# Start-up staging of the eight selected tables, depth of the one-hot ring, and placement of the half-width selection in the DLRM tower kernel

A Trainium2 kernel in raw Bass, reviewed for correctness before it was run.

## The reference

~~~python
import numpy as np
import jax
import jax.numpy as jnp
def _softmax(x, axis=-1):
    return jax.nn.softmax(x, axis=axis)
def _gelu(x):
    return jax.nn.gelu(x, approximate=True)
def _silu(x):
    return jax.nn.silu(x)
def _sigmoid(x):
    return jax.nn.sigmoid(x)
def _layernorm(x, axis=-1, eps=1e-05):
    m = jnp.mean(x, axis=axis, keepdims=True)
    v = jnp.var(x, axis=axis, keepdims=True)
    return (x - m) / jnp.sqrt(v + eps)
def _scatter_add(tgt, idx, src, axis=0):
    return tgt.at[idx].add(src)
def _segment_sum(src, seg, n):
    return jax.ops.segment_sum(src, seg, n)
kernel_name = 'mk_dlrm_tower_d1_rec_r8_c2ff87'
def setup_inputs(seed: int=0):
    np.random.seed(seed)
    _w = jnp.asarray
    def _rec_inputs():
        import jax
        import jax.numpy as jnp
        _tk = jax.random.key(seed)
        dense_ctx = jax.random.normal(jax.random.fold_in(_tk, 190), (2048, 16), jnp.float32)
        ids = jnp.stack([jax.random.randint(jax.random.fold_in(_tk, 200 + f), (2048,), 0, v, jnp.int32) for f, v in enumerate([125000, 12500, 1250, 1250, 12500, 12500, 12500, 1250, 1250, 12500, 1250, 1250, 1250, 12500, 1000, 12500, 1250, 12500, 1000, 1250, 1000, 1250, 1000, 1000, 1250, 1250, 1000])], axis=1)
        tbl_0 = 0.05 * jax.random.normal(jax.random.fold_in(_tk, 500 + 0), (125000, 128), jnp.float32)
        tbl_1 = 0.05 * jax.random.normal(jax.random.fold_in(_tk, 500 + 1), (12500, 128), jnp.float32)
        tbl_2 = 0.05 * jax.random.normal(jax.random.fold_in(_tk, 500 + 2), (1250, 128), jnp.float32)
        tbl_3 = 0.05 * jax.random.normal(jax.random.fold_in(_tk, 500 + 3), (1250, 128), jnp.float32)
        tbl_4 = 0.05 * jax.random.normal(jax.random.fold_in(_tk, 500 + 4), (12500, 128), jnp.float32)
        tbl_5 = 0.05 * jax.random.normal(jax.random.fold_in(_tk, 500 + 5), (12500, 128), jnp.float32)
        tbl_6 = 0.05 * jax.random.normal(jax.random.fold_in(_tk, 500 + 6), (12500, 128), jnp.float32)
        tbl_7 = 0.05 * jax.random.normal(jax.random.fold_in(_tk, 500 + 7), (1250, 128), jnp.float32)
        tbl_8 = 0.05 * jax.random.normal(jax.random.fold_in(_tk, 500 + 8), (1250, 128), jnp.float32)
        tbl_9 = 0.05 * jax.random.normal(jax.random.fold_in(_tk, 500 + 9), (12500, 128), jnp.float32)
        tbl_10 = 0.05 * jax.random.normal(jax.random.fold_in(_tk, 500 + 10), (1250, 128), jnp.float32)
        tbl_11 = 0.05 * jax.random.normal(jax.random.fold_in(_tk, 500 + 11), (1250, 128), jnp.float32)
        tbl_12 = 0.05 * jax.random.normal(jax.random.fold_in(_tk, 500 + 12), (1250, 128), jnp.float32)
        tbl_13 = 0.05 * jax.random.normal(jax.random.fold_in(_tk, 500 + 13), (12500, 128), jnp.float32)
        tbl_14 = 0.05 * jax.random.normal(jax.random.fold_in(_tk, 500 + 14), (1000, 128), jnp.float32)
        tbl_15 = 0.05 * jax.random.normal(jax.random.fold_in(_tk, 500 + 15), (12500, 128), jnp.float32)
        tbl_16 = 0.05 * jax.random.normal(jax.random.fold_in(_tk, 500 + 16), (1250, 128), jnp.float32)
        tbl_17 = 0.05 * jax.random.normal(jax.random.fold_in(_tk, 500 + 17), (12500, 128), jnp.float32)
        tbl_18 = 0.05 * jax.random.normal(jax.random.fold_in(_tk, 500 + 18), (1000, 128), jnp.float32)
        tbl_19 = 0.05 * jax.random.normal(jax.random.fold_in(_tk, 500 + 19), (1250, 128), jnp.float32)
        tbl_20 = 0.05 * jax.random.normal(jax.random.fold_in(_tk, 500 + 20), (1000, 128), jnp.float32)
        tbl_21 = 0.05 * jax.random.normal(jax.random.fold_in(_tk, 500 + 21), (1250, 128), jnp.float32)
        tbl_22 = 0.05 * jax.random.normal(jax.random.fold_in(_tk, 500 + 22), (1000, 128), jnp.float32)
        tbl_23 = 0.05 * jax.random.normal(jax.random.fold_in(_tk, 500 + 23), (1000, 128), jnp.float32)
        tbl_24 = 0.05 * jax.random.normal(jax.random.fold_in(_tk, 500 + 24), (1250, 128), jnp.float32)
        tbl_25 = 0.05 * jax.random.normal(jax.random.fold_in(_tk, 500 + 25), (1250, 128), jnp.float32)
        tbl_26 = 0.05 * jax.random.normal(jax.random.fold_in(_tk, 500 + 26), (1000, 128), jnp.float32)
        _rk = jax.random.fold_in(_tk, 7)
        W_top1 = 0.0521996 * jax.random.normal(jax.random.fold_in(_tk, 801), (367, 512), jnp.float32)
        W_top2 = 0.0441942 * jax.random.normal(jax.random.fold_in(_tk, 802), (512, 256), jnp.float32)
        W_top3 = 0.0625 * jax.random.normal(jax.random.fold_in(_tk, 803), (256, 1), jnp.float32)
        b_top1 = jnp.zeros((512,), jnp.float32)
        b_top2 = jnp.zeros((256,), jnp.float32)
        return (dense_ctx, ids, tbl_0, tbl_1, tbl_2, tbl_3, tbl_4, tbl_5, tbl_6, tbl_7, tbl_8, tbl_9, tbl_10, tbl_11, tbl_12, tbl_13, tbl_14, tbl_15, tbl_16, tbl_17, tbl_18, tbl_19, tbl_20, tbl_21, tbl_22, tbl_23, tbl_24, tbl_25, tbl_26, W_top1, b_top1, W_top2, b_top2, W_top3)
    dense_ctx, ids, tbl_0, tbl_1, tbl_2, tbl_3, tbl_4, tbl_5, tbl_6, tbl_7, tbl_8, tbl_9, tbl_10, tbl_11, tbl_12, tbl_13, tbl_14, tbl_15, tbl_16, tbl_17, tbl_18, tbl_19, tbl_20, tbl_21, tbl_22, tbl_23, tbl_24, tbl_25, tbl_26, W_top1, b_top1, W_top2, b_top2, W_top3 = _rec_inputs()
    def _L0_rec_setup():
        import jax, jax.numpy as jnp
        import numpy as np
        B, F, D = (2048, 27, 128)
        _TRIL_I, _TRIL_J = np.tril_indices(F, k=-1)
        key = jax.random.key(seed)
        features = jax.random.normal(key, (B, F, D), dtype=jnp.float32)
        return {'features': features}
    _L0_rec_all = _L0_rec_setup()
    _L0_rec_in = {k: v for k, v in _L0_rec_all.items() if k in ()}
    del _L0_rec_all
    return {'dense_ctx': dense_ctx, 'ids': ids, 'tbl_0': tbl_0, 'tbl_1': tbl_1, 'tbl_2': tbl_2, 'tbl_3': tbl_3, 'tbl_4': tbl_4, 'tbl_5': tbl_5, 'tbl_6': tbl_6, 'tbl_7': tbl_7, 'tbl_8': tbl_8, 'tbl_9': tbl_9, 'tbl_10': tbl_10, 'tbl_11': tbl_11, 'tbl_12': tbl_12, 'tbl_13': tbl_13, 'tbl_14': tbl_14, 'tbl_15': tbl_15, 'tbl_16': tbl_16, 'tbl_17': tbl_17, 'tbl_18': tbl_18, 'tbl_19': tbl_19, 'tbl_20': tbl_20, 'tbl_21': tbl_21, 'tbl_22': tbl_22, 'tbl_23': tbl_23, 'tbl_24': tbl_24, 'tbl_25': tbl_25, 'tbl_26': tbl_26, 'W_top1': W_top1, 'b_top1': b_top1, 'W_top2': W_top2, 'b_top2': b_top2, 'W_top3': W_top3}
def reference(dense_ctx, ids, tbl_0, tbl_1, tbl_2, tbl_3, tbl_4, tbl_5, tbl_6, tbl_7, tbl_8, tbl_9, tbl_10, tbl_11, tbl_12, tbl_13, tbl_14, tbl_15, tbl_16, tbl_17, tbl_18, tbl_19, tbl_20, tbl_21, tbl_22, tbl_23, tbl_24, tbl_25, tbl_26, W_top1, b_top1, W_top2, b_top2, W_top3):
    import jax
    import jax.numpy as jnp
    def _L0_rec_ref(features):
        import jax, jax.numpy as jnp
        import numpy as np
        B, F, D = (2048, 27, 128)
        _TRIL_I, _TRIL_J = np.tril_indices(F, k=-1)
        xactions = jnp.einsum('bfd,bgd->bfg', features, features)
        activations = xactions[:, _TRIL_I, _TRIL_J]
        return activations
    e = jnp.stack([tbl_0[ids[:, 0]], tbl_1[ids[:, 1]], tbl_2[ids[:, 2]], tbl_3[ids[:, 3]], tbl_4[ids[:, 4]], tbl_5[ids[:, 5]], tbl_6[ids[:, 6]], tbl_7[ids[:, 7]], tbl_8[ids[:, 8]], tbl_9[ids[:, 9]], tbl_10[ids[:, 10]], tbl_11[ids[:, 11]], tbl_12[ids[:, 12]], tbl_13[ids[:, 13]], tbl_14[ids[:, 14]], tbl_15[ids[:, 15]], tbl_16[ids[:, 16]], tbl_17[ids[:, 17]], tbl_18[ids[:, 18]], tbl_19[ids[:, 19]], tbl_20[ids[:, 20]], tbl_21[ids[:, 21]], tbl_22[ids[:, 22]], tbl_23[ids[:, 23]], tbl_24[ids[:, 24]], tbl_25[ids[:, 25]], tbl_26[ids[:, 26]]], axis=1)
    z = _L0_rec_ref(e)
    z = z.reshape(z.shape[0], -1)
    h = jnp.concatenate([z, dense_ctx], axis=1)
    h = jnp.maximum(h @ W_top1 + b_top1, 0.0)
    h = jnp.maximum(h @ W_top2 + b_top2, 0.0)
    y = h @ W_top3
    return y
_drawn_inputs = setup_inputs
def setup_inputs(seed=0):
    import zlib
    import numpy as np
    out = dict(_drawn_inputs(seed))
    spreads = {'b_top1': (0.0, 0.1), 'b_top2': (0.0, 0.1)}
    factors = {}
    for name, (base, spread) in spreads.items():
        noise = np.random.default_rng([zlib.crc32(name.encode()), seed]).standard_normal(out[name].shape)
        drawn = base * np.exp(spread * noise) if base else spread * noise
        out[name] = jnp.asarray(drawn.astype(out[name].dtype))
    for name, factor in factors.items():
        out[name] = (out[name] * factor).astype(out[name].dtype)
    return out
~~~

## The kernel before

This version passed the check below.

~~~python
from contextlib import ExitStack
import numpy as np
import concourse.bass as bass
from concourse import mybir
F32 = mybir.dt.float32
F32R = mybir.dt.float32r
I32 = mybir.dt.int32
ALU = mybir.AluOpType
ACT = mybir.ActivationFunctionType
P = 128
BATCH = 2048
DIM = 128
NF = 27
ROWS = [125000, 12500, 1250, 1250, 12500, 12500, 12500, 1250, 1250, 12500, 1250, 1250, 1250, 12500,
        1000, 12500, 1250, 12500, 1000, 1250, 1000, 1250, 1000, 1000, 1250, 1250, 1000]
N_SELECTED = 8
SELECTED = sorted(range(NF), key=lambda f: ROWS[f])[:N_SELECTED]
SHARED = SELECTED[-1]
GATHERED = [f for f in range(NF) if f not in SELECTED] + [SHARED]
NG = len(GATHERED)
ORDER = GATHERED + SELECTED[:-1]
TILE = 128
TILES = 2
CHUNK = TILE * TILES
CHUNKS = BATCH // CHUNK
RP = 125
BLOCKS = [ROWS[f] // RP for f in SELECTED]
BLOCK_AT = [sum(BLOCKS[:i]) for i in range(N_SELECTED)]
WIDTH = [CHUNK] * (N_SELECTED - 1) + [TILE]
SELECTED_SLOT = [NG + i for i in range(N_SELECTED - 1)] + [NG - 1]
SET = 5
SETS = [(i, b, min(SET * CHUNK // WIDTH[i], n - b)) for i, n in enumerate(BLOCKS)
        for b in range(0, n, SET * CHUNK // WIDTH[i])]
NS = len(SETS)
SET_RING = 5
AHEAD = min(4, SET_RING)
STAGES = 5
SLOT = 32
QUAD = 4
MS = SLOT * (QUAD - 1) + NF
GROUP = 32
GROUPS = TILE // GROUP
TURNS = [[(s, min(4, n - s)) for s in range(0, n, 4)] for n in (NG, NG - 1)]
NT = len(TURNS[0])
PAIRS = NF * (NF - 1) // 2
PACKED = PAIRS + NF // 2
DENSE = 16
H1, H2 = 512, 256
N1, N2 = H1 // P, H2 // P
CONTRACT = PACKED + DENSE
KC = -(-CONTRACT // P)
DENSE_AT = PACKED % P
FIRST_HALF = [step for step in [("select", 0), ("select", 1), ("turn", 0), ("select", 2), ("turn", 1), ("select", 3),
              ("turn", 2), ("select", 4), ("turn", 3), ("select", 5), ("turn", 4), ("select", 6), ("select", 7), ("select", 8)]
              if step[0] == "turn" or step[1] < N_SELECTED]
SECOND_HALF = [("layer2", 2), ("turn", 0), ("product", 0), ("layer3", 2), ("product", 1), ("turn", 1),
               ("product", 2), ("turn", 2), ("layer1", 0), ("turn", 3), ("product", 3), ("turn", 4), ("layer1", 1),
               ("product", 4), ("product", 5), ("product", 6), ("product", 7)]
LAST_HALF = [("layer2", 2), ("product", 0), ("layer3", 2), ("product", 1), ("turn", 0), ("product", 2),
             ("turn", 1), ("product", 3), ("turn", 2), ("layer1", 0), ("turn", 3), ("turn", 4), ("product", 4),
             ("product", 5), ("product", 6), ("product", 7), ("layer1", 1), ("last1", 0), ("layer2", 1),
             ("last2", 0), ("layer3", 1), ("last3", 0), ("last1", 1), ("last2", 1), ("last3", 1)]
assert NT <= 5 and NS % SET_RING == 0 and all(ROWS[f] % RP == 0 for f in SELECTED)
assert len(TURNS[0]) == len(TURNS[1]) and N1 + N2 <= N_SELECTED and N1 == 4
def packing():
    runs, left = [], list(range(0, NF - 1, 2))
    for c in range(KC):
        room = size = P if c < KC - 1 else DENSE_AT
        for g in list(left):
            if 2 * (NF - 1 - g) <= room:
                runs.append((g, NF - 1 - g, c, size - room))
                room -= 2 * (NF - 1 - g)
                left.remove(g)
    assert not left
    return runs
RUNS = packing()
POOL_RUNS = [run for n, run in enumerate(RUNS) if n % 8 in (1, 4, 7)]
SYNC_RUNS = [run for run in RUNS if run not in POOL_RUNS]
REPACK = 16 * (len(RUNS) + 1)
def second_half(k):
    if not isinstance(k, int):
        return SECOND_HALF
    back = {"layer1": lambda i: 1, "layer2": lambda i: i, "layer3": lambda i: i}
    steps = LAST_HALF if k == CHUNKS - 1 else SECOND_HALF
    return [(kind, i) for kind, i in steps if kind not in back or back[kind](i) <= k]
def dlrm_program(nc, ids_gathered, ids_selected, tables, dense_t, w1, b1, w2, b2, w3, y):
    with ExitStack() as ctx:
        def sb(name, shape, dt=F32):
            return ctx.enter_context(nc.sbuf_tensor(name, shape, dt))
        def ps(name, shape):
            return ctx.enter_context(nc.psum_tensor(name, shape, F32))
        def sem(name):
            return ctx.enter_context(nc.semaphore(name))
        ids_all = sb("ids_all", [P, BATCH // P * NG], I32)
        ids_now = sb("ids_now", [P, TILES, NG], I32)
        gathered = sb("gathered", [P, TILES, NG, DIM])
        ids_rep = sb("ids_rep", [P, N_SELECTED, CHUNK], I32)
        table_hi = sb("table_hi", [RP, sum(BLOCKS), DIM], F32R)
        table_lo = sb("table_lo", [RP, sum(BLOCKS), DIM], F32R)
        row_id = sb("row_id", [RP, sum(BLOCKS)])
        one_hot = sb("one_hot", [RP, SET_RING, SET * CHUNK], F32R)
        feats = sb("feats", [P, CHUNK, SLOT])
        blocks = sb("blocks", [P, NF - 1, CHUNK])
        raw = blocks[:].rearrange("p g s -> p (g s)")
        packed = sb("packed", [P, KC, CHUNK])
        packed_last = sb("packed_last", [P, KC, CHUNK])
        w1_sb = sb("w1_sb", [P, KC, H1])
        w2_sb = sb("w2_sb", [P, N1, H2])
        w3_sb = sb("w3_sb", [P, N2])
        b1_sb = sb("b1_sb", [P, N1])
        b2_sb = sb("b2_sb", [P, N2])
        h1 = sb("h1", [P, N1, CHUNK])
        h2 = sb("h2", [P, N2, CHUNK])
        y_sb = sb("y_sb", [P, BATCH // TILE])
        ident = sb("ident", [P, P])
        ps_t = ps("ps_t", [P, 4, TILE])
        ps_s = ps("ps_s", [P, 2, 512])
        ps_g = ps("ps_g", [P, 2, 2, 512])
        ps_m = ps("ps_m", [P, 2, CHUNK])
        ps_last1 = [[ps_t[:, n, :] for n in range(N1)], [ps_g[:, n // 2, n % 2, 0:TILE] for n in range(N1)]]
        ps_last2 = [[ps_s[:, j, n * TILE:(n + 1) * TILE] for n in range(N2)] for j in range(TILES)]
        h_last = ids_rep[:].bitcast(F32)
        ids_loaded = sem("ids_loaded")
        ids_staged = sem("ids_staged")
        gathers_begun = sem("gathers_begun")
        rows_gathered = [[sem(f"rows_gathered{j}_{i}") for i in range(NT)] for j in range(TILES)]
        ids_rep_loaded = sem("ids_rep_loaded")
        raw_loaded = [sem(f"raw_loaded{i}") for i in range(STAGES)]
        weights_loaded = sem("weights_loaded")
        hi_made = sem("hi_made")
        lo_made = sem("lo_made")
        row_ids_made = sem("row_ids_made")
        ident_zeroed = sem("ident_zeroed")
        ident_made = sem("ident_made")
        pads_zeroed = sem("pads_zeroed")
        one_hot_made = sem("one_hot_made")
        one_hot_used = sem("one_hot_used")
        selected_copied = sem("selected_copied")
        turned = sem("turned")
        turned_copied = sem("turned_copied")
        products_made = sem("products_made")
        blocks_by_act = sem("blocks_by_act")
        blocks_by_dve = sem("blocks_by_dve")
        packed_ready = sem("packed_ready")
        last_by_sync = [[sem(f"last_by_sync{j}_{c}") for c in range(KC)] for j in range(TILES)]
        last_by_pool = [[sem(f"last_by_pool{j}_{c}") for c in range(KC)] for j in range(TILES)]
        l1_made = sem("l1_made")
        h1_made = sem("h1_made")
        l2_made = sem("l2_made")
        h2_made = sem("h2_made")
        l3_made = sem("l3_made")
        y_made = sem("y_made")
        y_stored = sem("y_stored")
        def at_least(eng, semaphore, value):
            if not isinstance(value, int) or value > 0:
                eng.wait_ge(semaphore, value)
        def pack_run(to, run, cols):
            g, n, c, p = run
            return (to[p:p + 2 * n, c, cols], blocks[g + 1:NF, g:g + 2, cols])
        block = ctx.enter_context(nc.Block())
        @block.sync
        def _(sp):
            def load_ids_rep(k):
                src = ids_selected[:, bass.ds(k * CHUNK, CHUNK)]
                sp.dma_start(ids_rep[:], src.partition_broadcast(P)).then_inc(ids_rep_loaded, 16)
            def pack(k):
                at_least(sp, l1_made, 2 * k)
                sp.dma_start(packed[DENSE_AT:DENSE_AT + DENSE, KC - 1, :],
                             dense_t[:, bass.ds(k * CHUNK, CHUNK)]).then_inc(packed_ready, 16)
                sp.wait_ge(blocks_by_act, TILES * GROUPS * (k + 1))
                sp.wait_ge(blocks_by_dve, TILES * GROUPS * (k + 1))
                for run in RUNS:
                    sp.dma_start(*pack_run(packed, run, slice(0, CHUNK))).then_inc(packed_ready, 16)
            sp.dma_start(ids_all[:], ids_gathered).then_inc(ids_loaded, 16)
            load_ids_rep(0)
            for i, f in enumerate(SELECTED):
                if i >= STAGES:
                    sp.wait_ge(lo_made, i - STAGES + 1)
                sp.dma_start(raw[0:RP, (i % STAGES) * max(BLOCKS) * DIM:][:, 0:BLOCKS[i] * DIM],
                             tables[f].rearrange("(p b) d -> p (b d)", p=RP)).then_inc(raw_loaded[i % STAGES], 16)
            for c in range(KC):
                n = min(P, CONTRACT - c * P)
                sp.dma_start(w1_sb[0:n, c, :], w1[c * P:c * P + n, :]).then_inc(weights_loaded, 16)
            sp.dma_start(w2_sb[:], w2.rearrange("(c p) n -> p c n", p=P)).then_inc(weights_loaded, 16)
            sp.dma_start(w3_sb[:], w3).then_inc(weights_loaded, 16)
            sp.dma_start(b1_sb[:], b1).then_inc(weights_loaded, 16)
            sp.dma_start(b2_sb[:], b2).then_inc(weights_loaded, 16)
            sp.wait_ge(one_hot_made, NS)
            load_ids_rep(1)
            pack(0)
            with sp.Fori(1, CHUNKS - 1) as k:
                sp.wait_ge(one_hot_made, NS * (k + 1))
                load_ids_rep(k + 1)
                pack(k)
            last = CHUNKS - 1
            for j in range(TILES):
                cols = slice(j * TILE, (j + 1) * TILE)
                sp.dma_start(packed_last[DENSE_AT:DENSE_AT + DENSE, KC - 1, cols],
                             dense_t[:, last * CHUNK + j * TILE:][:, 0:TILE]).then_inc(last_by_sync[j][KC - 1], 16)
                sp.wait_ge(blocks_by_act, TILES * GROUPS * last + GROUPS * (j + 1))
                sp.wait_ge(blocks_by_dve, TILES * GROUPS * last + GROUPS * (j + 1))
                for run in SYNC_RUNS:
                    sp.dma_start(*pack_run(packed_last, run, cols)).then_inc(last_by_sync[j][run[2]], 16)
            sp.wait_ge(y_made, 1 + CHUNKS - 1 + TILES)
            sp.dma_start(y, y_sb[:]).then_inc(y_stored, 16)
            sp.wait_ge(y_stored, 16)
        @block.gpsimd
        def _(pool):
            pool.memset(ident[:], 0.0).then_inc(ident_zeroed, 1)
            pool.wait_ge(ident_zeroed, 1)
            pool.affine_select(out=ident[:], in_=ident[:], compare_op=ALU.not_equal, fill=1.0, base=0,
                               pattern=[[-1, P]], channel_multiplier=1).then_inc(ident_made, 1)
            for at, n in zip(BLOCK_AT, BLOCKS):
                pool.iota(row_id[:, at:at + n], [[1, n]], base=0, channel_multiplier=n,
                          allow_small_or_imprecise_dtypes=True).then_inc(row_ids_made, 1)
            def gather(k):
                for j in range(TILES):
                    for i, (first, n) in enumerate(TURNS[j]):
                        pool.wait_ge(ids_staged, TILES * NT * k + NT * j + i + 1)
                        pool.sem_inc(gathers_begun)
                        for s in range(first, first + n):
                            pool.indirect_dma_start(
                                gathered[:, j, s, :], None, tables[GATHERED[s]],
                                bass.IndirectOffsetOnAxis(ids_now[:, j, s:s + 1], 0),
                            ).then_inc(rows_gathered[j][i], 16)
            gather(0)
            with pool.Fori(1, CHUNKS) as k:
                gather(k)
            for j in range(TILES):
                cols = slice(j * TILE, (j + 1) * TILE)
                pool.wait_ge(blocks_by_act, TILES * GROUPS * (CHUNKS - 1) + GROUPS * (j + 1))
                pool.wait_ge(blocks_by_dve, TILES * GROUPS * (CHUNKS - 1) + GROUPS * (j + 1))
                for run in POOL_RUNS:
                    pool.dma_start(*pack_run(packed_last, run, cols)).then_inc(last_by_pool[j][run[2]], 16)
        @block.tensor
        def _(pe):
            def select(k, i):
                if i == 0:
                    at_least(pe, selected_copied, N_SELECTED * k)
                elif i >= 2:
                    pe.wait_ge(selected_copied, N_SELECTED * k + i - 1)
                if isinstance(k, int):
                    pe.wait_ge(lo_made, i + 1)
                width = WIDTH[i]
                for at, (table, first, n) in enumerate(SETS):
                    if table != i:
                        continue
                    pe.wait_ge(one_hot_made, NS * k + at + 1)
                    for b in range(n):
                        rows, picks = BLOCK_AT[i] + first + b, one_hot[:, at % SET_RING, b * width:(b + 1) * width]
                        pe.matmul(ps_s[:, i % 2, 0:width], table_hi[:, rows, :], picks, start=(first + b == 0),
                                  stop=False)
                        mm = pe.matmul(ps_s[:, i % 2, 0:width], table_lo[:, rows, :], picks, start=False,
                                       stop=(first + b == BLOCKS[i] - 1))
                    mm.then_inc(one_hot_used, 1)
            def turn(k, j, i):
                first, n = TURNS[j][i]
                pe.wait_ge(rows_gathered[j][i], 16 * n * (k + 1))
                at_least(pe, turned_copied, TILES * NT * k + NT * j + i)
                for s in range(n):
                    mm = pe.transpose(ps_t[:, s, :], gathered[:, j, first + s, :], ident[:])
                mm.then_inc(turned, 1)
            def product(k, j, q):
                if q == 0:
                    pe.wait_ge(turned_copied, TILES * NT * k + NT * (j + 1))
                if q == 0 and j == 0:
                    pe.wait_ge(selected_copied, N_SELECTED * (k + 1))
                n = GROUPS * j + q
                at_least(pe, blocks_by_act, TILES * GROUPS * k + n - 1)
                at_least(pe, blocks_by_dve, TILES * GROUPS * k + n - 1)
                for u in range(GROUP // QUAD):
                    s0 = j * TILE + q * GROUP + u * QUAD
                    four = feats[:, s0:s0 + QUAD, :]
                    out = ps_g[0:MS, n % 2, u // 4, (u % 4) * QUAD * (NF - 1):(u % 4 + 1) * QUAD * (NF - 1)]
                    mm = pe.matmul(out, four.rearrange("p s f -> p (s f)")[:, 0:MS], four[:, :, 0:NF - 1],
                                   start=True, stop=True)
                mm.then_inc(products_made, 1)
            def layer1(m, half):
                if half == 0:
                    pe.wait_ge(packed_ready, REPACK * (m + 1))
                    pe.wait_ge(y_made, 1 + m)
                else:
                    pe.wait_ge(h1_made, N1 * m + N1 // 2)
                for n in range(2):
                    out = 2 * half + n
                    for c in range(KC):
                        kk = min(P, CONTRACT - c * P)
                        mm = pe.matmul(ps_m[:, n, :], w1_sb[0:kk, c, out * P:(out + 1) * P],
                                       packed[0:kk, c, :], start=(c == 0), stop=(c == KC - 1))
                mm.then_inc(l1_made, 1)
            def layer2(m):
                pe.wait_ge(h1_made, N1 * (m + 1))
                for n in range(N2):
                    for c in range(N1):
                        mm = pe.matmul(ps_m[:, n, :], w2_sb[:, c, n * P:(n + 1) * P], h1[:, c, :],
                                       start=(c == 0), stop=(c == N1 - 1))
                mm.then_inc(l2_made, 1)
            def layer3(m):
                pe.wait_ge(h2_made, N2 * (m + 1))
                for j in range(TILES):
                    for c in range(N2):
                        mm = pe.matmul(ps_m[:, 0, j:j + 1], h2[:, c, j * TILE:(j + 1) * TILE],
                                       w3_sb[:, c:c + 1], start=(c == 0), stop=(c == N2 - 1))
                mm.then_inc(l3_made, 1)
            def last1(j):
                if j == 0:
                    pe.wait_ge(turned_copied, TILES * NT * CHUNKS)
                    steps = [(n, c) for n in range(N1) for c in range(KC)]
                else:
                    pe.wait_ge(blocks_by_act, TILES * GROUPS * CHUNKS)
                    pe.wait_ge(blocks_by_dve, TILES * GROUPS * CHUNKS)
                    steps = [(n, c) for c in range(KC) for n in range(N1)]
                for n, c in steps:
                    if n == 0:
                        by_sync = sum(run[2] == c for run in SYNC_RUNS) + (c == KC - 1)
                        pe.wait_ge(last_by_sync[j][c], 16 * by_sync)
                        pe.wait_ge(last_by_pool[j][c], 16 * sum(run[2] == c for run in POOL_RUNS))
                    kk = min(P, CONTRACT - c * P)
                    mm = pe.matmul(ps_last1[j][n], w1_sb[0:kk, c, n * P:(n + 1) * P],
                                   packed_last[0:kk, c, j * TILE:(j + 1) * TILE],
                                   start=(c == 0), stop=(c == KC - 1))
                    if c == KC - 1 and (j == 1 or n == N1 - 1):
                        mm.then_inc(l1_made, 1)
            def last2(j):
                if j == 0:
                    pe.wait_ge(selected_copied, N_SELECTED * CHUNKS)
                for n in range(N2):
                    for c in range(N1):
                        if n == 0:
                            pe.wait_ge(h1_made, N1 * (CHUNKS - 1 + j) + c + 1)
                        mm = pe.matmul(ps_last2[j][n], w2_sb[:, c, n * P:(n + 1) * P],
                                       h_last[:, c, j * TILE:(j + 1) * TILE], start=(c == 0), stop=(c == N1 - 1))
                mm.then_inc(l2_made, 1)
            def last3(j):
                pe.wait_ge(h2_made, N2 * (CHUNKS + j))
                for c in range(N2):
                    mm = pe.matmul(ps_last1[j][0][:, 0:1], h_last[:, N1 + c, j * TILE:(j + 1) * TILE],
                                   w3_sb[:, c:c + 1], start=(c == 0), stop=(c == N2 - 1))
                mm.then_inc(l3_made, 1)
            def turn_of_loop(k):
                for kind, i in FIRST_HALF:
                    if kind == "select":
                        select(k, i)
                    else:
                        turn(k, 0, i)
                for kind, i in second_half(k):
                    if kind == "turn":
                        turn(k, 1, i)
                    if kind == "product":
                        product(k, i // GROUPS, i % GROUPS)
                    if kind == "layer1":
                        layer1(k - 1, i)
                    if kind == "layer2":
                        layer2(k - i)
                    if kind == "layer3":
                        layer3(k - i)
                    if kind == "last1":
                        last1(i)
                    if kind == "last2":
                        last2(i)
                    if kind == "last3":
                        last3(i)
            pe.sem_inc(l2_made)
            pe.sem_inc(l3_made)
            pe.wait_ge(ident_made, 1)
            pe.wait_ge(pads_zeroed, 1)
            turn_of_loop(0)
            pe.wait_ge(weights_loaded, 16 * (KC + 4))
            turn_of_loop(1)
            with pe.Fori(2, CHUNKS - 1) as k:
                turn_of_loop(k)
            turn_of_loop(CHUNKS - 1)
        def copy_blocks(eng, copy, k, n, samples, done):
            if n == 0:
                at_least(eng, packed_ready, REPACK * k)
            eng.wait_ge(products_made, TILES * GROUPS * k + n + 1)
            for s in samples:
                wide = ps_g[SLOT * s:SLOT * s + NF, n % 2, :, 0:4 * QUAD * (NF - 1)]
                src = wide.rearrange("p b (u t g) -> p b u t g", u=4, t=QUAD)[:, :, :, s, :]
                dst = blocks[0:NF, :, n * GROUP:(n + 1) * GROUP].rearrange(
                    "p g (b u t) -> p b u t g", b=2, u=4)[:, :, :, s, :]
                last = copy(dst, src)
            last.then_inc(done, 1)
        @block.scalar
        def _(act):
            def copy(dst, src):
                return act.activation(dst, src, ACT.Copy)
            def copy_selected(k, i):
                if i == 0:
                    at_least(act, products_made, TILES * GROUPS * k)
                act.wait_ge(one_hot_used, NS * k + sum(t <= i for t, _, _ in SETS))
                copy(feats[:, CHUNK - WIDTH[i]:, SELECTED_SLOT[i]], ps_s[:, i % 2, 0:WIDTH[i]]).then_inc(selected_copied, 1)
            def copy_turned(k, j, i, more):
                if i == 0:
                    at_least(act, products_made, TILES * GROUPS * (k - 1) + GROUPS * (j + 1))
                act.wait_ge(turned, TILES * NT * k + NT * j + i + 1)
                first, n = TURNS[j][i]
                dst = feats[:, j * TILE:(j + 1) * TILE, first:first + n].rearrange("p s f -> p f s")
                copy(dst, ps_t[:, 0:n, :]).then_inc(turned_copied, 1)
                if more:
                    stage_ids(k + 1, j, i)
            def stage_ids(k, j, i):
                first, n = TURNS[j][i]
                act.activation(ids_now[:, j, first:first + n],
                               ids_all[:, bass.ds((k * TILES + j) * NG + first, n)],
                               ACT.Copy).then_inc(ids_staged, 1)
            def relu1(m, half):
                if half == 0:
                    act.wait_ge(l2_made, 1 + m)
                act.wait_ge(l1_made, 2 * m + half + 1)
                for n in range(2):
                    out = 2 * half + n
                    act.activation(h1[:, out, :], ps_m[:, n, :], ACT.Relu,
                                   bias=b1_sb[:, out:out + 1]).then_inc(h1_made, 1)
            def last_relu1(j):
                for n in range(N1):
                    act.wait_ge(l1_made, 2 * (CHUNKS - 1) + (1 if j == 0 else n + 2))
                    act.activation(h_last[:, n, j * TILE:(j + 1) * TILE], ps_last1[j][n], ACT.Relu,
                                   bias=b1_sb[:, n:n + 1]).then_inc(h1_made, 1)
            def turn_of_loop(k, more):
                for kind, i in FIRST_HALF:
                    if kind == "select":
                        copy_selected(k, i)
                    else:
                        copy_turned(k, 0, i, more)
                if isinstance(k, int) and k == 0:
                    act.wait_ge(lo_made, N_SELECTED)
                for kind, i in second_half(k):
                    if kind == "turn":
                        copy_turned(k, 1, i, more)
                    if kind == "product":
                        copy_blocks(act, copy, k, i, (0, 1), blocks_by_act)
                    if kind == "layer1":
                        relu1(k - 1, i)
                    if kind == "last1":
                        last_relu1(i)
            act.wait_ge(ids_loaded, 16)
            for j in range(TILES):
                for i in range(NT):
                    stage_ids(0, j, i)
            for i in range(N_SELECTED):
                act.wait_ge(raw_loaded[i % STAGES], 16 * (i // STAGES + 1))
                src = raw[0:RP, (i % STAGES) * max(BLOCKS) * DIM:][:, 0:BLOCKS[i] * DIM]
                copy(table_hi[:, BLOCK_AT[i]:BLOCK_AT[i] + BLOCKS[i], :].rearrange("p b d -> p (b d)"),
                     src).then_inc(hi_made, 1)
            turn_of_loop(0, True)
            act.wait_ge(weights_loaded, 16 * (KC + 4))
            turn_of_loop(1, True)
            with act.Fori(2, CHUNKS - 1) as k:
                turn_of_loop(k, True)
            turn_of_loop(CHUNKS - 1, False)
        @block.vector
        def _(dve):
            def make_one_hot(k, at):
                i, first, n = SETS[at]
                width = WIDTH[i]
                if at == 0:
                    dve.wait_ge(ids_rep_loaded, 16 * (k + 1))
                at_least(dve, one_hot_used, NS * k + at - SET_RING + 1)
                rows = slice(BLOCK_AT[i] + first, BLOCK_AT[i] + first + n)
                dve.tensor_tensor(
                    one_hot[:, at % SET_RING, 0:n * width].rearrange("p (b s) -> p b s", b=n),
                    ids_rep[0:RP, i, CHUNK - width:].unsqueeze(1).broadcast_to([RP, n, width]),
                    row_id[:, rows].unsqueeze(2).broadcast_to([RP, n, width]), ALU.is_equal,
                ).then_inc(one_hot_made, 1)
            def relu2(m):
                dve.wait_ge(l3_made, 1 + m)
                dve.wait_ge(l2_made, 1 + m + 1)
                for n in range(N2):
                    dve.tensor_scalar(h2[:, n, :], ps_m[:, n, :], b2_sb[:, n:n + 1], 0.0,
                                      ALU.add, ALU.max).then_inc(h2_made, 1)
            def finish(m):
                dve.wait_ge(l3_made, 1 + m + 1)
                dve.tensor_copy(y_sb[:, bass.ds(m * TILES, TILES)], ps_m[:, 0, 0:TILES]).then_inc(y_made, 1)
            def last_relu2(j):
                dve.wait_ge(l2_made, 1 + CHUNKS + j)
                for n in range(N2):
                    dve.tensor_scalar(h_last[:, N1 + n, j * TILE:(j + 1) * TILE], ps_last2[j][n],
                                      b2_sb[:, n:n + 1], 0.0, ALU.add, ALU.max).then_inc(h2_made, 1)
            def last_finish(j):
                at = (CHUNKS - 1) * TILES + j
                dve.wait_ge(l3_made, 1 + CHUNKS + j)
                dve.tensor_copy(y_sb[:, at:at + 1], ps_last1[j][0][:, 0:1]).then_inc(y_made, 1)
            def turn_of_loop(k, more):
                for at in range(AHEAD, NS):
                    make_one_hot(k, at)
                for kind, i in second_half(k):
                    if kind == "product":
                        copy_blocks(dve, dve.tensor_copy, k, i, (2, 3), blocks_by_dve)
                        ahead = i - (TILES * GROUPS - AHEAD)
                        if more and ahead >= 0:
                            make_one_hot(k + 1, ahead)
                    if kind == "layer2":
                        relu2(k - i)
                    if kind == "layer3":
                        finish(k - i)
                    if kind == "last2":
                        last_relu2(i)
                    if kind == "last3":
                        last_finish(i)
            dve.sem_inc(y_made)
            dve.memset(feats[:, :, NF:SLOT], 0.0).then_inc(pads_zeroed, 1)
            dve.wait_ge(row_ids_made, N_SELECTED)
            for i in range(N_SELECTED):
                src = raw[0:RP, (i % STAGES) * max(BLOCKS) * DIM:][:, 0:BLOCKS[i] * DIM]
                rows = slice(BLOCK_AT[i], BLOCK_AT[i] + BLOCKS[i])
                dve.wait_ge(hi_made, i + 1)
                dve.tensor_tensor(table_lo[:, rows, :].rearrange("p b d -> p (b d)"), src,
                                  table_hi[:, rows, :].rearrange("p b d -> p (b d)").bitcast(F32),
                                  ALU.subtract).then_inc(lo_made, 1)
                for at in range(AHEAD):
                    if SETS[at][0] == i:
                        make_one_hot(0, at)
            dve.wait_ge(lo_made, N_SELECTED)
            turn_of_loop(0, True)
            dve.wait_ge(weights_loaded, 16 * (KC + 4))
            turn_of_loop(1, True)
            with dve.Fori(2, CHUNKS - 1) as k:
                turn_of_loop(k, True)
            turn_of_loop(CHUNKS - 1, False)
def kernel(**inputs):
    import concourse.bacc as bacc
    from concourse.bass_utils import run_bass_kernel_spmd
    def tril_row(f, g):
        a, b = max(ORDER[f], ORDER[g]), min(ORDER[f], ORDER[g])
        return a * (a - 1) // 2 + b
    x = {name: np.asarray(a) for name, a in inputs.items()}
    w1 = np.zeros((CONTRACT, H1), x["W_top1"].dtype)
    for first, n, c, p in RUNS:
        for row, (f, g) in enumerate((f, g) for f in range(first + 1, NF) for g in (first, first + 1)):
            if f != g:
                w1[c * P + p + row] = x["W_top1"][tril_row(f, g)]
    w1[PACKED:] = x["W_top1"][PAIRS:]
    laid = {
        "ids_gathered": x["ids"][:, GATHERED].reshape(BATCH // P, P, NG).transpose(1, 0, 2).reshape(P, -1),
        "ids_selected": x["ids"][:, SELECTED].T,
        "dense_t": x["dense_ctx"].T,
        "w1": w1,
        "b1": x["b_top1"].reshape(N1, P).T,
        "w2": x["W_top2"],
        "b2": x["b_top2"].reshape(N2, P).T,
        "w3": x["W_top3"].reshape(N2, P).T,
    }
    for f in range(NF):
        laid[f"tbl_{f}"] = x[f"tbl_{f}"]
    nc = bacc.Bacc("TRN2", target_bir_lowering=False, num_devices=1)
    arrays, ap = {}, {}
    for name, a in laid.items():
        arrays[f"{name}_dram"] = np.ascontiguousarray(a)
        ap[name] = nc.dram_tensor(f"{name}_dram", a.shape, mybir.dt.from_np(a.dtype), kind="ExternalInput").ap()
    y = nc.dram_tensor("y_dram", (P, BATCH // P), F32, kind="ExternalOutput").ap()
    dlrm_program(nc, ap["ids_gathered"], ap["ids_selected"], [ap[f"tbl_{f}"] for f in range(NF)],
                 ap["dense_t"], ap["w1"], ap["b1"], ap["w2"], ap["b2"], ap["w3"], y)
    done = run_bass_kernel_spmd(nc, [arrays], core_ids=[0])
    return done.results[0]["y_dram"].T.reshape(BATCH, 1)
~~~

## The change

The change shortens start-up. All eight selected tables load at once into memory that is idle at that point (`gathered[:, 1]` and `blocks`), and the hi/lo split of the later tables is interleaved with chunk 0's selections. One-hot sets are now built a full ring of five ahead, earlier in the second half. The half-width selection 7 moves into the second half, because only the second tile's products need it.

~~~diff
--- before.py
+++ after.py
@@ -32,10 +32,11 @@
 SETS = [(i, b, min(SET * CHUNK // WIDTH[i], n - b)) for i, n in enumerate(BLOCKS)
         for b in range(0, n, SET * CHUNK // WIDTH[i])]
 NS = len(SETS)
 SET_RING = 5
-AHEAD = min(4, SET_RING)
-STAGES = 5
+AHEAD = SET_RING
+RAW_AHEAD = 4
+RAW_IN_GATHERED = 2
 SLOT = 32
 QUAD = 4
 MS = SLOT * (QUAD - 1) + NF
 GROUP = 32
@@ -49,15 +50,14 @@
 N1, N2 = H1 // P, H2 // P
 CONTRACT = PACKED + DENSE
 KC = -(-CONTRACT // P)
 DENSE_AT = PACKED % P
-FIRST_HALF = [step for step in [("select", 0), ("select", 1), ("turn", 0), ("select", 2), ("turn", 1), ("select", 3),
-              ("turn", 2), ("select", 4), ("turn", 3), ("select", 5), ("turn", 4), ("select", 6), ("select", 7), ("select", 8)]
-              if step[0] == "turn" or step[1] < N_SELECTED]
-SECOND_HALF = [("layer2", 2), ("turn", 0), ("product", 0), ("layer3", 2), ("product", 1), ("turn", 1),
+FIRST_HALF = [("select", 0), ("select", 1), ("turn", 0), ("select", 2), ("turn", 1), ("select", 3),
+              ("turn", 2), ("select", 4), ("turn", 3), ("select", 5), ("turn", 4), ("select", 6)]
+SECOND_HALF = [("layer2", 2), ("select", 7), ("turn", 0), ("product", 0), ("layer3", 2), ("product", 1), ("turn", 1),
                ("product", 2), ("turn", 2), ("layer1", 0), ("turn", 3), ("product", 3), ("turn", 4), ("layer1", 1),
                ("product", 4), ("product", 5), ("product", 6), ("product", 7)]
-LAST_HALF = [("layer2", 2), ("product", 0), ("layer3", 2), ("product", 1), ("turn", 0), ("product", 2),
+LAST_HALF = [("layer2", 2), ("select", 7), ("product", 0), ("layer3", 2), ("product", 1), ("turn", 0), ("product", 2),
              ("turn", 1), ("product", 3), ("turn", 2), ("layer1", 0), ("turn", 3), ("turn", 4), ("product", 4),
              ("product", 5), ("product", 6), ("product", 7), ("layer1", 1), ("last1", 0), ("layer2", 1),
              ("last2", 0), ("layer3", 1), ("last3", 0), ("last1", 1), ("last2", 1), ("last3", 1)]
 assert NT <= 5 and NS % SET_RING == 0 and all(ROWS[f] % RP == 0 for f in SELECTED)
@@ -100,9 +100,8 @@
         row_id = sb("row_id", [RP, sum(BLOCKS)])
         one_hot = sb("one_hot", [RP, SET_RING, SET * CHUNK], F32R)
         feats = sb("feats", [P, CHUNK, SLOT])
         blocks = sb("blocks", [P, NF - 1, CHUNK])
-        raw = blocks[:].rearrange("p g s -> p (g s)")
         packed = sb("packed", [P, KC, CHUNK])
         packed_last = sb("packed_last", [P, KC, CHUNK])
         w1_sb = sb("w1_sb", [P, KC, H1])
         w2_sb = sb("w2_sb", [P, N1, H2])
@@ -124,9 +123,9 @@
         ids_staged = sem("ids_staged")
         gathers_begun = sem("gathers_begun")
         rows_gathered = [[sem(f"rows_gathered{j}_{i}") for i in range(NT)] for j in range(TILES)]
         ids_rep_loaded = sem("ids_rep_loaded")
-        raw_loaded = [sem(f"raw_loaded{i}") for i in range(STAGES)]
+        raw_loaded = [sem(f"raw_loaded{i}") for i in range(N_SELECTED)]
         weights_loaded = sem("weights_loaded")
         hi_made = sem("hi_made")
         lo_made = sem("lo_made")
         row_ids_made = sem("row_ids_made")
@@ -150,8 +149,12 @@
         h2_made = sem("h2_made")
         l3_made = sem("l3_made")
         y_made = sem("y_made")
         y_stored = sem("y_stored")
+        def raw_table(i):
+            place, first = (gathered[:, 1], 0) if i < RAW_IN_GATHERED else (blocks[:], RAW_IN_GATHERED)
+            at = (BLOCK_AT[i] - BLOCK_AT[first]) * DIM
+            return place.rearrange("p a b -> p (a b)")[0:RP, at:at + BLOCKS[i] * DIM]
         def at_least(eng, semaphore, value):
             if not isinstance(value, int) or value > 0:
                 eng.wait_ge(semaphore, value)
         def pack_run(to, run, cols):
@@ -173,12 +176,9 @@
                     sp.dma_start(*pack_run(packed, run, slice(0, CHUNK))).then_inc(packed_ready, 16)
             sp.dma_start(ids_all[:], ids_gathered).then_inc(ids_loaded, 16)
             load_ids_rep(0)
             for i, f in enumerate(SELECTED):
-                if i >= STAGES:
-                    sp.wait_ge(lo_made, i - STAGES + 1)
-                sp.dma_start(raw[0:RP, (i % STAGES) * max(BLOCKS) * DIM:][:, 0:BLOCKS[i] * DIM],
-                             tables[f].rearrange("(p b) d -> p (b d)", p=RP)).then_inc(raw_loaded[i % STAGES], 16)
+                sp.dma_start(raw_table(i), tables[f].rearrange("(p b) d -> p (b d)", p=RP)).then_inc(raw_loaded[i], 16)
             for c in range(KC):
                 n = min(P, CONTRACT - c * P)
                 sp.dma_start(w1_sb[0:n, c, :], w1[c * P:c * P + n, :]).then_inc(weights_loaded, 16)
             sp.dma_start(w2_sb[:], w2.rearrange("(c p) n -> p c n", p=P)).then_inc(weights_loaded, 16)
@@ -214,8 +214,10 @@
                 pool.iota(row_id[:, at:at + n], [[1, n]], base=0, channel_multiplier=n,
                           allow_small_or_imprecise_dtypes=True).then_inc(row_ids_made, 1)
             def gather(k):
                 for j in range(TILES):
+                    if isinstance(k, int) and j == 1:
+                        pool.wait_ge(lo_made, RAW_IN_GATHERED)
                     for i, (first, n) in enumerate(TURNS[j]):
                         pool.wait_ge(ids_staged, TILES * NT * k + NT * j + i + 1)
                         pool.sem_inc(gathers_begun)
                         for s in range(first, first + n):
@@ -262,10 +264,9 @@
                 mm.then_inc(turned, 1)
             def product(k, j, q):
                 if q == 0:
                     pe.wait_ge(turned_copied, TILES * NT * k + NT * (j + 1))
-                if q == 0 and j == 0:
-                    pe.wait_ge(selected_copied, N_SELECTED * (k + 1))
+                    pe.wait_ge(selected_copied, N_SELECTED * (k + 1) - (1 if j == 0 else 0))
                 n = GROUPS * j + q
                 at_least(pe, blocks_by_act, TILES * GROUPS * k + n - 1)
                 at_least(pe, blocks_by_dve, TILES * GROUPS * k + n - 1)
                 for u in range(GROUP // QUAD):
@@ -343,8 +344,10 @@
                         select(k, i)
                     else:
                         turn(k, 0, i)
                 for kind, i in second_half(k):
+                    if kind == "select":
+                        select(k, i)
                     if kind == "turn":
                         turn(k, 1, i)
                     if kind == "product":
                         product(k, i // GROUPS, i % GROUPS)
@@ -384,8 +387,12 @@
         @block.scalar
         def _(act):
             def copy(dst, src):
                 return act.activation(dst, src, ACT.Copy)
+            def make_hi(i):
+                act.wait_ge(raw_loaded[i], 16)
+                copy(table_hi[:, BLOCK_AT[i]:BLOCK_AT[i] + BLOCKS[i], :].rearrange("p b d -> p (b d)"),
+                     raw_table(i)).then_inc(hi_made, 1)
             def copy_selected(k, i):
                 if i == 0:
                     at_least(act, products_made, TILES * GROUPS * k)
                 act.wait_ge(one_hot_used, NS * k + sum(t <= i for t, _, _ in SETS))
@@ -420,13 +427,17 @@
             def turn_of_loop(k, more):
                 for kind, i in FIRST_HALF:
                     if kind == "select":
                         copy_selected(k, i)
+                        if isinstance(k, int) and k == 0 and i + RAW_AHEAD < N_SELECTED:
+                            make_hi(i + RAW_AHEAD)
                     else:
                         copy_turned(k, 0, i, more)
                 if isinstance(k, int) and k == 0:
                     act.wait_ge(lo_made, N_SELECTED)
                 for kind, i in second_half(k):
+                    if kind == "select":
+                        copy_selected(k, i)
                     if kind == "turn":
                         copy_turned(k, 1, i, more)
                     if kind == "product":
                         copy_blocks(act, copy, k, i, (0, 1), blocks_by_act)
@@ -437,13 +448,10 @@
             act.wait_ge(ids_loaded, 16)
             for j in range(TILES):
                 for i in range(NT):
                     stage_ids(0, j, i)
-            for i in range(N_SELECTED):
-                act.wait_ge(raw_loaded[i % STAGES], 16 * (i // STAGES + 1))
-                src = raw[0:RP, (i % STAGES) * max(BLOCKS) * DIM:][:, 0:BLOCKS[i] * DIM]
-                copy(table_hi[:, BLOCK_AT[i]:BLOCK_AT[i] + BLOCKS[i], :].rearrange("p b d -> p (b d)"),
-                     src).then_inc(hi_made, 1)
+            for i in range(RAW_AHEAD):
+                make_hi(i)
             turn_of_loop(0, True)
             act.wait_ge(weights_loaded, 16 * (KC + 4))
             turn_of_loop(1, True)
             with act.Fori(2, CHUNKS - 1) as k:
@@ -481,16 +489,16 @@
                 at = (CHUNKS - 1) * TILES + j
                 dve.wait_ge(l3_made, 1 + CHUNKS + j)
                 dve.tensor_copy(y_sb[:, at:at + 1], ps_last1[j][0][:, 0:1]).then_inc(y_made, 1)
             def turn_of_loop(k, more):
-                for at in range(AHEAD, NS):
-                    make_one_hot(k, at)
+                if not (isinstance(k, int) and k == 0):
+                    for at in range(AHEAD, NS):
+                        make_one_hot(k, at)
                 for kind, i in second_half(k):
                     if kind == "product":
                         copy_blocks(dve, dve.tensor_copy, k, i, (2, 3), blocks_by_dve)
-                        ahead = i - (TILES * GROUPS - AHEAD)
-                        if more and ahead >= 0:
-                            make_one_hot(k + 1, ahead)
+                        if more and 0 <= i - 1 < AHEAD:
+                            make_one_hot(k + 1, i - 1)
                     if kind == "layer2":
                         relu2(k - i)
                     if kind == "layer3":
                         finish(k - i)
@@ -501,15 +509,14 @@
             dve.sem_inc(y_made)
             dve.memset(feats[:, :, NF:SLOT], 0.0).then_inc(pads_zeroed, 1)
             dve.wait_ge(row_ids_made, N_SELECTED)
             for i in range(N_SELECTED):
-                src = raw[0:RP, (i % STAGES) * max(BLOCKS) * DIM:][:, 0:BLOCKS[i] * DIM]
                 rows = slice(BLOCK_AT[i], BLOCK_AT[i] + BLOCKS[i])
                 dve.wait_ge(hi_made, i + 1)
-                dve.tensor_tensor(table_lo[:, rows, :].rearrange("p b d -> p (b d)"), src,
+                dve.tensor_tensor(table_lo[:, rows, :].rearrange("p b d -> p (b d)"), raw_table(i),
                                   table_hi[:, rows, :].rearrange("p b d -> p (b d)").bitcast(F32),
                                   ALU.subtract).then_inc(lo_made, 1)
-                for at in range(AHEAD):
+                for at in range(NS):
                     if SETS[at][0] == i:
                         make_one_hot(0, at)
             dve.wait_ge(lo_made, N_SELECTED)
             turn_of_loop(0, True)
~~~

## The check

The check is the build for the chip, then a run in the instruction-level simulator with its race detector on. The run must end, and the outputs must be finite and agree with the reference within bounds. The ways it can end:

A. it passes
B. a data race: two accesses to the same memory (SBUF, PSUM or DRAM) that nothing orders, a PSUM bank conflict among them
C. a semaphore race: a wait that different increments can meet, or an increment or clear that is not ordered with a wait and can change what the wait sees
D. deadlock or hang: instructions wait on each other for ever, whether the build finds the cycle, the simulator stops, or the run times out
E. NaN or inf turns up in an output or on the way
F. wrong values: finite, but they differ from the reference by more than the check allows
G. a read of memory that was never written or still holds another tile's data, or an access out of bounds
H. the build refuses the kernel: no space, an operand or instruction that the hardware rules do not allow, or a check of the builder such as low-precision accumulation
I. the chip stops the program with an error

## The review, before the run

Constants: NG = 20, BLOCKS = [8]*6 + [10, 10], BLOCK_AT = 0, 8, 16, 24, 32, 40, 48, 58. The sets per table are 2, 2, 2, 2, 2, 2, 2, 1, so NS = 15. CHUNKS = 8.

**Raw staging, space.** Tables 0 and 1 need 16*128 = 2048 elements and `gathered[:, 1]` holds 2560. Tables 2 to 7 need 52*128 = 6656, exactly the 26*256 of `blocks`. The last slice ends at 5376 + 1280 = 6656. Places are disjoint and each load has its own `raw_loaded[i]`.

**Raw staging, reuse of `gathered[:, 1]`.** Readers are ACT (`make_hi`) and DVE (the subtract). The chunk-0 gather for j = 1 waits `pool.wait_ge(lo_made, RAW_IN_GATHERED)`. DVE waits `hi_made` before each subtract, so lo_made = 2 covers the loads and both readers. It needs the hi copies before ACT's loop and two subtracts, none of which wait for that gather.

**Raw staging, reuse of `blocks`.** ACT keeps `act.wait_ge(lo_made, N_SELECTED)` before its second half and DVE waits the same before `turn_of_loop(0)`. That covers the first `copy_blocks`.

**Start-up deadlock (least trusted).** DVE builds all 15 sets inside the table loop, while ACT makes hi 4 to 7 only after `copy_selected(0, 0..3)`.
- Sets 0 to 4 need no release. Set `at` >= 5 needs one_hot_used >= at - 4.
- Table 2: set 5 needs 1 use. Table 3: sets 6 and 7 need 2 and 3. Select 0 and select 1 supply these, using sets 0 to 3 and lo 1 and 2.
- Table 4 needs hi 5, which follows copy 0 (2 uses). Sets 8 and 9 need 4 and 5, reached in select 2.
- Table 5 needs hi 6 after copy 1. Sets 10 and 11 need 6 and 7, reached in select 3.
- Table 6 needs hi 7 after copy 2. Sets 12 and 13 need 8 and 9, reached in select 4.
- Table 7 needs hi 8 after copy 3. Set 14 needs 10, the end of select 4.

PE's turns between selections wait only for j = 0 gathers and earlier ACT copies. No cycle exists. ACT's wait for lo_made 8 follows `make_hi(7)`, and select 6 needs only sets 12 and 13.

**Ring in later chunks.** `make_one_hot(k + 1, i - 1)` for i = 1 to 5 needs 15k + 11 to 15k + 15 uses. PE issues select 7, which gives use 15k + 15, before product 0. Sets 5 to 14 follow at the top of the next turn, so each set is made once.

**ids_rep.** Set 0 of k+1 now waits after product 1. SP loads it once one_hot_made >= 15(k+1), reached at the top of chunk k (for chunk 0 in the table loop), and, for k of 1 or more, after `pack(k - 1)`, which depends only on work of chunk k-1 and before. The overwrite follows every reader of chunk k. `h_last` aliases ids_rep only after select 7 of the last chunk.

**Select 7 moved.** PE, ACT and all variants of the second half carry it. `second_half` does not filter "select". Bank 1 of `ps_s` is free because PE waits for 8k + 6 copies. The next `select(k+1, 0)` waits for 8(k+1), covering bank 1 too. `last2(0)` waits for all 64 copies before reusing `ps_s`.

**feats.** Copy 7 writes samples 128 to 255 of slot 19. Products 0 to 3 read samples 0 to 127, where slot 19 comes from the gather, so 8k + 7 copies suffice. Product 4 waits for 8(k+1). Copy 0 still waits for all products of the previous chunk.

**MLP chain.** `finish(k-2)` precedes DVE's new wait for ids_rep, so layer1's `y_made` wait is safe. PE's layer2 precedes select 7 and needs only relu1 of the previous chunk.

**Semaphores.** hi_made, lo_made, one_hot_made, one_hot_used and selected_copied each have one incrementing engine, in order. About 58 semaphores are used.

**Build and numerics.** No use of `raw` or `STAGES` remains. `gathered[:, 1]` merges to a contiguous row. The hi/lo arithmetic and layouts are unchanged, and every staged element is written before being read.

Chances: A 91%, B 3%, C 1%, D 2%, E 0.5%, F 1%, G 0.5%, H 1%, I 0%.
Forecast: A

## The result

The version passed the check.

## Why

The run passed, with the race detector on. No run with a part left out is shown, so what follows is counted from the code, and every slip described is not run.

**Start-up order between ACT, DVE and PE.** This is the riskiest place, because ACT now makes hi 4 to 7 behind copies of chunk 0 while DVE builds all 15 sets inside the table loop.
- DVE handles table i only after `dve.wait_ge(hi_made, i + 1)`, and ACT issues `make_hi(i + RAW_AHEAD)` right after `copy_selected(k, i)`. So table 4 needs copy 0, and table 7 needs copy 3.
- Set `at` needs `at - 4` uses. Set 9 needs 5, the first use of select 2, which takes sets 4 and 5 and lo 3. Set 14 needs 10, the last use of select 4.
- Each demand points to a table DVE has already finished, so the order has no cycle.

A slip would be to put `act.wait_ge(lo_made, N_SELECTED)` ahead of the first half. `make_hi(4)` comes later in ACT's code, so ACT would wait for lo 8 while DVE waited for hi 5.

**Staging memory.** Tables 0 and 1 take 2048 of the 2560 elements of `gathered[:, 1]`. Tables 2 to 7 end at 5376 + 1280 = 6656, exactly the row of `blocks`. The first gather into tile 1 waits `pool.wait_ge(lo_made, RAW_IN_GATHERED)`. That value means the second subtract is done, and `hi_made` in front of it covers ACT's reads and both loads. Without this line the gather would overwrite partitions 0 to 124 with nothing ordering it against those reads. `blocks` is guarded by the waits for `lo_made` 8 on both engines that write it after the staging loads.

**Ring of five.** The early sets 0 to 4 of chunk k+1 need 15k+11 to 15k+15 uses. PE issues `("select", 7)` before `("product", 0)`, and DVE builds set 0 only after copying product 1, so all these uses are already in PE's earlier code. The top of the next turn builds sets 5 to 14, so each set is made once. Chunk 0 skips that top loop because the table loop already made its sets. Without that skip, chunk 0 would make sets 5 to 14 twice and the counts of `one_hot_made` would run ahead.

**Fresh ids.** Set 0 of chunk k+1 waits for `ids_rep_loaded` at 16(k+2). SP loads after `one_hot_made` reaches 15(k+1), which is met at the top of chunk k (for chunk 0 in the table loop), and for k of 1 or more after `pack(k - 1)`, which needs only blocks of chunk k-1 and an earlier layer 1. DVE's earlier wait therefore closes no loop.

**Select 7 in the second half.** PE and ACT both carry the new branch. If ACT lacked it, `selected_copied` would stop one short and `product` for j = 1 would hang. Copy 7 writes samples 128 to 255 of slot 19, while products 0 to 3 read samples 0 to 127. The split wait `N_SELECTED * (k + 1) - (1 if j == 0 else 0)` matches that. Bank 1 of `ps_s` is free because select 7 waits for 8k+6 copies, which include copy 5.

The evidence does not settle whether start-up became faster, as no timing is shown. It also does not show how close the result lies to the check's bounds.

## On a chip

The pass leaves open the speed gained at start-up and the accuracy of the float32r hi/lo split on a chip; nothing shown measures either. ACT and DVE may still read the same banks of `ps_g` at the same time, on partitions from 0 and 32 against 64 and 96 by the code, and the Trainium skill's page "PSUM — Partial Sum Buffer" reports different quadrants of one bank as clean on trn2.

## The review in hindsight

The review forecast the pass and named the right place as least trusted. The deciding step was the start-up table of demands: for tables 2 to 7 it set the uses that their sets need, and for tables 4 to 7 also the hi count, against the selection or copy that supplies them, and found each supplier earlier in the order.

The checks of `gathered[:, 1]`, of the 6656 elements in `blocks`, and of the split wait in `product` closed the race candidates with lines of code rather than with trust.

One wording is loose. "Sets 8 and 9 need 4 and 5, reached in select 2" holds for 5. Use 4 already comes at the end of select 1, whose sets are 2 and 3. The same holds for the demands 6 and 8 of sets 10 and 12, which are met one selection earlier than stated. The error places the release too late, so the conclusion of no cycle stands.

## What to carry to other kernels

When start-up work is interleaved with the first trip of a pipeline, write out per engine which count each wait needs and which instruction supplies it, and check that each supplier needs only work already finished. When idle memory is borrowed for staging, find, for every engine or queue that later writes each region, its first write and the wait in front of it, and check that the wait covers all readers and the load. When a step moves to another half of a loop, check that every engine that takes part in it carries it and recount each wait that used its total.
